# A change to a kernel

A Trainium2 kernel in raw Bass. Each change is traced through the code before it is run; then its result is given, and at the end why.

## The inputs

From the reference program:

~~~python
kernel_name = 'mk_flamingo_gated_d2_seqx_r8_b89a95'
~~~

The reference program's inputs, by name, type and shape:

~~~text
x: float32 [4, 512, 128]
ctx_1024: float32 [4, 77, 128]
g_xattn: float32 [2]
g_ffn: float32 [2]
L0_ffn_router_w: float32 [128, 64]
L0_ffn_shared_gate_w: float32 [128, 64]
L0_ffn_shared_up_w: float32 [128, 64]
L0_ffn_shared_down_w: float32 [64, 128]
L0_ffn_expert_gate_k: float32 [64, 128, 64]
L0_ffn_expert_up_k: float32 [64, 128, 64]
L0_ffn_expert_down_k: float32 [64, 64, 128]
L1_xattn_Wq: float32 [128, 128]
L1_xattn_bq: float32 [128]
L1_xattn_Wk: float32 [128, 128]
L1_xattn_bk: float32 [128]
L1_xattn_Wv: float32 [128, 128]
L1_xattn_bv: float32 [128]
L1_xattn_Wo: float32 [128, 128]
L1_xattn_bo: float32 [128]
L1_ffn_gate_w: float32 [8, 128]
L1_ffn_wg: float32 [8, 344, 128]
L1_ffn_wu: float32 [8, 344, 128]
L1_ffn_wd: float32 [8, 128, 344]
L1_ffn_swg: float32 [344, 128]
L1_ffn_swu: float32 [344, 128]
L1_ffn_swd: float32 [128, 344]
~~~

## The kernel

This version passes the check below. Parts that the changes do not touch are left out, as marked.

~~~python
from contextlib import ExitStack
import concourse.bass as bass
import concourse.mybir as mybir
from concourse.alu_op_type import AluOpType as ALU
F32 = mybir.dt.float32
F32R = mybir.dt.float32r
F16 = mybir.dt.float16
U32 = mybir.dt.uint32
I32 = mybir.dt.int32
ACT = mybir.ActivationFunctionType
AX_X = mybir.AxisListType.X
P = 128
# ... lines 13 to 16 left out
def program(nc, x, ctx_1024, g_xattn, g_ffn, r0_w, sg0, su0, sd0, eg0, eu0, ed0,
            Wq, bq, Wk, bk, Wv, bv, Wo, bo, r1_w, wg1, wu1, wd1, swg1, swu1, swd1, out):
    B, S, H = x.shape
    KEYS = ctx_1024.shape[1]
    TOK = B * S
    TILES = TOK // P
    TPB = S // P
    assert H == P and S == 512 and B == 4
    CH, CW = 15, 35
    COLS = CH * CW
    PAD = COLS - S
    HALF = (KEYS + 1) // 2
    LOWER = KEYS - HALF
    FIRST_ROWS, DIST_ROWS = 24, 40
    KROWS = 64 + DIST_ROWS
    SLOTS = HALF + CH - 1
    MEET = HALF - 1
    FIRST_SLOT = [0, 64]
    LSLOT = 64 + SLOTS + 1
# ... lines 36 to 48 left out
    CHUNKS = TOK // 512
# ... lines 50 to 63 left out
    RG = 4
    RROWS, RHEADS = P // RG, HEADS // RG
    RCOLS = RHEADS * KEYS
    RCH = -(-RCOLS // P)
    PAIR = 2
    UNITS, UPB = TILES // PAIR, TPB // PAIR
    UTOK = PAIR * P
    assert RROWS == RHEADS * HD and RCOLS <= 512 and 2 * UTOK <= 512 and 2 * RHEADS <= RROWS
    CHUNK_ROWS = [min(P, RCOLS - P * c) for c in range(RCH)]
# ... lines 73 to 81 left out
    with ctx:
# ... lines 83 to 86 left out
        bank_quad = ctx.enter_context(nc.psum_tensor("bank_quad", [P, RG, 512], F32))
        bank_pair = ctx.enter_context(nc.psum_tensor("bank_pair", [P, 2, 512], F32))
        ps = [bank_quad[:, r, :] for r in range(RG)]
        ps += [ctx.enter_context(nc.psum_tensor(f"bank{i}", [P, 512], F32)) for i in (4, 5)]
        ps += [bank_pair[:, r, :] for r in range(2)]
        scr_d = nc.dram_tensor("scr_d", (B, CH, LSLOT, CW), F32).ap()
        scr_one = nc.dram_tensor("scr_one", (TOK,), F32).ap()
        scr_w1 = nc.dram_tensor("scr_w1", (GROUPS[1], P, WIDE), F32).ap()
        scr_mask = [nc.dram_tensor("scr_mask0", (E0 // 2, B, 2, S), F32).ap(),
# ... lines 96 to 102 stand in the diff
        xn_lo = sb("xn_lo", [P, TOK], F32R)
        stat = sb("stat", [P, TILES, 6])
        mv = sb("mv", [P, TILES, 2])
# ... lines 106 to 108 left out
        ident = sb("ident", [P, P])
        ones = sb("ones", [P, P])
        gates = sb("gates", [P, 4])
        root_one = sb("root_one", [P, 1])
        tgate = sb("tgate", [P, 4])
        ctx_sb = sb("ctx_sb", [P, B, H])
# ... lines 115 to 120 left out
        TABLE = 2 + 2 * CH
        CORNER, BASE, UP_VALID, LEFT_VALID = 0, 1, 2, 2 + CH
# ... lines 123 to 127 left out
        meet_pick = sb("meet_pick", [P, 2, CH, B])
# ... lines 129 to 191 left out
        dl = view([SLOTS, CW])
# ... lines 193 to 213 left out
        yT = view([CHUNKS, 512])
# ... lines 215 to 226 left out
        s_tg = sem("gates_ready")
# ... lines 228 to 277 left out
        FF = [dict((n, sem(f"ff{f}_{n}")) for n in (
            "whi", "wlo", "gate", "up", "silu", "t", "act", "ahi", "alo", "down", "yT", "back")) for f in range(2)]
# ... lines 280 to 289 left out
        s_x = [sem(f"x_loaded{b}") for b in range(B)]
# ... lines 291 to 299 left out
        s_zero = sem("scratch_zeroed")
        s_pool = sem("pool_step")
        s_dve = sem("dve_step")
# ... lines 303 to 313 left out
        s_ct = sem("ctx_transposed")
        s_ctn = sem("ctxT_scaled")
        s_ab = sem("dist_products")
        s_aa = sem("ctx_squared_sums")
# ... lines 318 to 320 left out
        s_blank = sem("lanes_blank")
# ... lines 322 to 335 left out
        s_xa = sem("aligned_sum")
        s_upd = sem("x_updated")
# ... lines 338 to 344 left out
        def wait_low(engine, k, b):
# ... lines 346 to 348 left out
            else:
                engine.wait_ge(s_xlo, B * (k - 1) + b + 1 - pool_before - (POOL_LOW if k in (1, 2) else 0))
# ... lines 351 to 358 left out
        def logit_bank(f, b):
            E = EXPERTS[f]
            bank, col = (2 + b % 2, 0) if f == 0 else (3, b * TPB * E)
# ... lines 362 to 372 left out
        def store_dist(engine, d, b, first, last, stored):
            rows = slice(64 * d + first, 64 * d + last)
            engine.dma_start(at(scr_d[b], rows.start * CW, [[CW, last - first], [LANE + CW, CH], [1, CW]]),
                             d2[rows, b, :].rearrange("i (c w) -> i c w", w=CW)).then_inc(stored, 16)
        def load_lanes(engine, d, b, first, last, loaded):
            engine.dma_start(dl[lanes(d, b), first:last].rearrange("c s w -> c (s w)"),
                             scr_d[b, :, FIRST_SLOT[d] + first:FIRST_SLOT[d] + last].rearrange("c s w -> c (s w)")).then_inc(loaded, 16)
# ... lines 380 to 401 left out
        def load_path(engine, part, d):
# ... lines 403 to 406 left out
            for b in range(B):
                cells = pmask[row:row + last - first, b, PAD * (1 - d):PAD * (1 - d) + COLS].rearrange("i (c w) -> i c w", w=CW)
                engine.dma_start(cells, at(scr_on[d, b], at_cell, [[CW, last - first], [lane, CH], [1, CW]])).then_inc(s_path[d], 16)
# ... lines 410 to 415 left out
        def load_prep(engine, g, r0, r1):
# ... lines 417 to 421 left out
            for rows, m, src in prep_rows(r0, r1):
                engine.dma_start(prep_in[rows, j, P * m:P * (m + 1)], src).then_inc(s_pin[j], 16)
# ... lines 424 to 433 left out
        def _(sp):
            for b in range(B):
                sp.dma_start(x_res[:, TPB * b:TPB * (b + 1), :], x_t[b]).then_inc(s_x[b], 16)
# ... lines 437 to 443 left out
            sp.dma_start(bv_row[:], bv.rearrange("(o p) -> o p", o=1)).then_inc(s_aw, 16)
            sp.dma_start(bo_all[:], bo.partition_broadcast(P)).then_inc(s_aw, 16)
# ... lines 446 to 451 stand in the diff
                sp.dma_start(w_raw[k * I0 // 2:(k + 1) * I0 // 2, 0, DOWN:DOWN + P],
                             sd0[k * I0 // 2:(k + 1) * I0 // 2]).then_inc(FF_RAW[0][0], 16)
# ... lines 454 to 460 left out
                    src = ed0[32 * k:32 * (k + 1)][r].rearrange("a i h -> (a i) h")
                    sp.dma_start(w_raw[I0 * k:I0 * (k + 1), j, DOWN:DOWN + P], src).then_inc(FF_RAW[0][j], 16)
# ... lines 463 to 473 stand in the diff
                for d in range(2):
                    store_dist(sp, d, b, 0, FIRST_ROWS, s_dst[b])
# ... lines 476 to 522 left out
            sp.wait_ge(s_upd, B)
# ... lines 524 to 557 left out
            for b in range(B):
                sp.wait_ge(s_upd, 2 * B + b + 1)
                sp.dma_start(out_t[b], x_res[:, TPB * b:TPB * (b + 1), :]).then_inc(s_out, 16)
            sp.wait_ge(s_out, 16 * B)
        @block.gpsimd
        def _(pool):
            nc.gpsimd.memset(w_raw[:, 0, :], 0.0).then_inc(s_pool, 1)
            nc.gpsimd.memset(ones[:], 1.0).then_inc(s_pool, 1)
# ... lines 566 to 588 left out
            nc.gpsimd.affine_select(out=repeat_lane[:].rearrange("p (d b c) -> p d b c", d=2, b=B),
                                    in_=ones[0:32].rearrange("p (d b c) -> p d b c", d=2, b=B), compare_op=ALU.is_equal,
                                    fill=0.0, base=0, pattern=[[-16, 2], [0, B], [-1, 16]], channel_multiplier=1).then_inc(s_pool, 1)
            nc.gpsimd.affine_select(out=meet_pick[:], in_=minus_ones[:, 0:2 * CH * B].rearrange("p (d c b) -> p d c b", d=2, c=CH),
                                    compare_op=ALU.is_equal, fill=0.0, base=0,
                                    pattern=[[-64, 2], [-1, CH], [-16, B]], channel_multiplier=1).then_inc(s_pool, 1)
            for d, signs in enumerate((ones, minus_ones)):
# ... lines 596 to 598 left out
            for first, step in ((0, -1), (64, 1)):
                nc.gpsimd.affine_select(out=flip[:, first:first + 64], in_=ones[:, 0:64], compare_op=ALU.is_equal, fill=0.0,
                                        base=first - MIRROR if first else 0, pattern=[[step, 64]], channel_multiplier=1).then_inc(s_pool, 1)
            def lane_constants(rows, first, left_from):
                nc.gpsimd.affine_select(out=by_lane[rows, CORNER:CORNER + 1], in_=rst[rows, 0, 0:1], compare_op=ALU.is_ge, fill=0.0,
                                        base=-first - 1, pattern=[[0, 1]], channel_multiplier=1).then_inc(s_pool, 1)
                nc.gpsimd.iota(by_lane[rows, BASE:BASE + 1], pattern=[[0, 1]], base=-CW * first - (S - 1 if first else 0),
                               channel_multiplier=CW, allow_small_or_imprecise_dtypes=True).then_inc(s_pool, 1)
                for col, base in ((UP_VALID, first), (LEFT_VALID, left_from)):
                    nc.gpsimd.affine_select(out=by_lane[rows, col:col + CH], in_=ones[rows, 0:CH], compare_op=ALU.is_ge, fill=1e6,
                                            base=-base, pattern=[[-1, CH]], channel_multiplier=1).then_inc(s_pool, 1)
# ... lines 610 to 613 left out
            def attention_prep():
                pool.wait_ge(s_khi, 1)
                nc.gpsimd.tensor_tensor(wq_lo[:], w4[:, 0, :], wq_hi[:].bitcast(F32), ALU.subtract).then_inc(s_wql, 1)
# ... lines 617 to 622 stand in the diff
            def low(k, b):
                pool.wait_ge(s_xhi, B * k + b + 1)
                nc.gpsimd.tensor_tensor(xn_lo[:, sl(b)], xT[:, sl(b)], xn_hi[:, sl(b)].bitcast(F32),
                                        ALU.subtract).then_inc(s_xlp, 1)
            def norm(k):
                for b in range(B + 1):
                    if b < B:
                        normalise(k, b)
                    if k in (1, 2) and 1 <= b <= POOL_LOW:
                        low(k, b - 1)
            norm(0)
            pool.wait_ge(s_lc, 1)
            nc.gpsimd.tensor_scalar(lane_columns[:], lane_columns[:], lane_table[:, BASE:BASE + 1], None, ALU.add).then_inc(s_pool, 1)
# ... lines 636 to 640 left out
            def attention():
                pool.wait_ge(s_aw, 16 * 8)
                pool.wait_ge(s_tg, 1)
                nc.gpsimd.tensor_scalar(bo_all[:], bo_all[:], tgate[:, 1:2], None, ALU.mult).then_inc(s_gbo, 1)
                pool.wait_ge(s_gbo, 1)
                pool.wait_ge(s_xn, 3 * B * ND)
                for b in range(B):
                    xb = x_res[:, TPB * b:TPB * (b + 1), :]
                    nc.gpsimd.tensor_tensor(xb, xb, bo_all[:].unsqueeze(1).broadcast_to([P, TPB, P]), ALU.add).then_inc(s_bias, 1)
# ... lines 650 to 677 left out
            norm(1)
            feed_forward(0)
            norm(2)
            attention()
            norm(3)
            feed_forward(1)
        @block.scalar
        def _(act):
            def context():
                act.wait_ge(s_ct, 1)
                turned = ps[6].rearrange("p (b r) -> p b r", b=B)
                nc.scalar.activation(ctxT_neg[:, :, 0:64], turned[:, :, 0:64], ACT.Copy, scale=-2.0)
                nc.scalar.activation(ctxT_neg[:, :, 64:KROWS], turned[:, :, MIRROR - KROWS + 1:MIRROR - 64 + 1][:, :, ::-1],
                                     ACT.Copy, scale=-2.0).then_inc(s_ctn, 1)
                for first, rows in ((0, slice(0, HALF)), (HALF, slice(64, 64 + LOWER))):
                    n = rows.stop - rows.start
                    nc.scalar.activation(ctxT[:, :, first:first + n], turned[:, :, rows], ACT.Copy).then_inc(s_ctn, 1)
            def lane_tables():
                act.wait_ge(s_lt, 1)
                nc.scalar.activation(lane_table[:], ps[7][:, 0:TABLE + B], ACT.Copy).then_inc(s_lc, 1)
                nc.scalar.activation(rst[:, 0, 0:1], ps[7][:, CORNER:CORNER + 1], ACT.Copy).then_inc(s_lane, 1)
            def root(k, b):
# ... lines 700 to 705 stand in the diff
                if k == 0:
                    nc.scalar.activation(xT0[:, b, :], bank[:], ACT.Copy).then_inc(s_xhi, 1)
# ... lines 708 to 710 left out
                else:
                    if k >= 1:
                        nc.scalar.activation(xT[:, sl(b)], bank[:], ACT.Copy).then_inc(s_xT, 1)
                    nc.scalar.activation(xn_hi[:, sl(b)], bank[:], ACT.Copy).then_inc(s_xhi, 1)
            def dist_root(b):
# ... lines 716 to 719 left out
                nc.scalar.activation(droot[0:KROWS, b, :], d2[0:KROWS, b, 0:S], ACT.Sqrt).then_inc(s_act, 1)
                act.wait_ge(s_act, b + 1)
                nc.scalar.activation(droot2[0:KROWS, b, :], droot[0:KROWS, b, :], ACT.Square).then_inc(s_root, 1)
            def query(n):
                act.wait_ge(s_qp, n + 1)
                nc.scalar.activation(xn_hi[:, 512 * n:512 * (n + 1)], query_bank(n)[:], ACT.Identity,
# ... lines 726 to 731 stand in the diff
                    if b >= 1 and not (k == 0 and b == B - 1):
                        high(k, b - 1)
                    if k == 0 and b == 1:
                        lane_tables()
                    if k == 2 and b >= 2:
                        query(b - 2)
                if k == 0:
                    act.wait_ge(s_lc, 1)
                    dist_root(0)
                    high(0, B - 2)
                    dist_root(1)
                if k in (0, 2):
                    high(k, B - 1)
                if k == 2:
                    query(B - 2)
                    query(B - 1)
            act.wait_ge(s_cz, 1)
            for first, keys in CTX_PARTS:
                act.dma_start(ctx_sb[first:first + keys.stop - keys.start], ctx_1024[:, keys].rearrange("b k d -> k b d")).then_inc(s_ctx, 16)
            act.wait_ge(s_pool, 2)
            nc.scalar.activation(root_one[:], ones[:, 0:1], ACT.Sqrt)
            nc.scalar.activation(dl, ones[:, 0:CW].unsqueeze(1).broadcast_to([P, SLOTS, CW]), ACT.Copy, scale=0.0).then_inc(s_blank, 1)
            norm(0)
            for b in range(2, B):
# ... lines 756 to 761 stand in the diff
            nc.scalar.activation(kT[:], ps[4][:, 0:B * KEYS], ACT.Identity, bias=bias2[:, 1:2])
            nc.scalar.activation(kT_hi[:], ps[4][:, 0:B * KEYS], ACT.Identity, bias=bias2[:, 1:2]).then_inc(s_khi, 1)
            nc.scalar.activation(ctxT4[:], ctxT[:].unsqueeze(2).broadcast_to([P, B, RHEADS, KEYS]), ACT.Copy).then_inc(s_c4, 1)
            later_rows(act, 1)
            act.wait_ge(s_khi, 1)
            def split_first(f):
                for g in range(2):
                    act.wait_ge(FF_RAW[f][g], 16 * RAW_DMAS[f])
                    nc.scalar.activation(w_hi[:, g, :], w_raw[:, g, :], ACT.Copy).then_inc(FF[f]["whi"], 1)
            def attention_zeros():
                def zeros(tile, n):
                    flat = tile.rearrange("p (n c) -> p n c", c=P)
                    nc.scalar.activation(flat, ones[:].unsqueeze(1).broadcast_to([P, n, P]), ACT.Copy, scale=0.0).then_inc(s_az, 1)
# ... lines 775 to 777 left out
            def value_block(c, i):
                rows = slice(0, CHUNK_ROWS[c])
# ... lines 780 to 782 left out
                nc.scalar.activation(vbd[rows, :, c, :, HD * i:HD * (i + 1)],
                                     ps[1 + c][rows].rearrange("p (b r i d) -> p b r i d", b=B, r=RG, i=RHEADS)[:, :, :, i, :],
                                     ACT.Copy, scale=key_head[rows, c, HD * i:HD * i + 1]).then_inc(s_vb, 1)
            split_first(0)
            for g in range(GROUPS[1]):
# ... lines 788 to 790 left out
                nc.scalar.activation(prep_out[:, g % 2, :], ps[7][:, 0:WIDE], ACT.Copy).then_inc(s_pout, 1)
                if g == GROUPS[1] - 1 - PREP:
                    nc.scalar.activation(prep_in[:, g % PREP].rearrange("p (n c) -> p n c", c=P),
                                         ones[:].unsqueeze(1).broadcast_to([P, 3, P]), ACT.Copy, scale=0.0).then_inc(s_pzero, 1)
# ... lines 795 to 800 left out
                if 2 <= g < 2 + RHEADS:
# ... lines 802 to 809 left out
                    nc.scalar.activation(head_minus[:, h, :], ones[:, 0:KEYS], ACT.Copy,
                                         scale=minus_row[:, h:h + 1]).then_inc(s_hm, 1)
# ... lines 812 to 817 left out
            nc.scalar.activation(router[1][:], ps[6][:, 0:E1], ACT.Copy).then_inc(s_r1, 1)
# ... lines 819 to 821 left out
            def scores0(b):
                act.wait_ge(s_logit, b + 1)
                nc.scalar.activation(aff[0][:, TPB * b:TPB * (b + 1), :], logit_bank(0, b), ACT.Sigmoid).then_inc(s_score, 1)
# ... lines 825 to 827 left out
            def feed_forward(f):
                units = CHUNKS * GROUPS[f]
                def hi(u, j):
# ... lines 831 to 834 left out
                    nc.scalar.activation(act_hi[:, j, :], act_a[:, j, :], ACT.Copy).then_inc(FF[f]["ahi"], 1)
                def unit(g, k, j, load=None):
                    u = CHUNKS * g + k
                    if k == SPLIT_AT and load is not None:
                        act.wait_ge(FF[f]["down"], CHUNKS * g)
                        act.wait_ge(FF_RAW[f][1 - j], load)
                        nc.scalar.activation(w_hi[:, 1 - j, :], w_raw[:, 1 - j, :], ACT.Copy).then_inc(FF[f]["whi"], 1)
# ... lines 842 to 858 left out
                        for k in range(CHUNKS):
                            unit(BODY * t + PEEL + i, k, (PEEL + i) % 2, raw_loaded(f, PEEL + i + 1) + raw_loaded(f, 0) * (BODY // 2) * t)
# ... lines 861 to 870 stand in the diff
                    rows = slice(0, CHUNK_ROWS[c])
                    act.wait_ge(s_sT, n + 1)
                    if u >= 1:
                        act.wait_ge(s_av, n - RCH + 1)
                    nc.scalar.activation(expT[rows, c], bank_quad[rows, :, 0:UTOK], ACT.Exp, scale=float(HD) ** -0.5).then_inc(s_exp, 1)
                def copy_sums(u):
# ... lines 877 to 879 left out
                    nc.scalar.activation(av_sums[:, u % 2].rearrange("p d t -> p (d t)"), ps[4][:], ACT.Copy).then_inc(s_nd, 1)
                def copy_most(u):
# ... lines 882 to 884 left out
                    nc.scalar.activation(mostT[:, u % 2, :], ps[5][:, UTOK:2 * UTOK], ACT.Copy).then_inc(s_mc, 1)
# ... lines 886 to 910 left out
        def _(pe):
            pe.wait_ge(s_ctx, 16 * len(CTX_PARTS))
            pe.wait_ge(s_pool, 3)
            for b in range(B):
                mm = nc.tensor.transpose(ps[6][:, P * b:P * (b + 1)], ctx_sb[:, b, :], ident[:])
            mm.then_inc(s_ct, 1)
            def tables():
                pe.wait_ge(s_pool, 26)
                nc.tensor.matmul(ps[7][:, 0:TABLE], repeat_lane[:], by_lane[:], start=True, stop=True)
                pe.wait_ge(s_aa, 1)
                nc.tensor.matmul(ps[7][:, TABLE:TABLE + B], flip[:], aa[:], start=True, stop=True).then_inc(s_lt, 1)
            def turn(k, b):
                if b >= 2 and k in (1, 2):
                    pe.wait_ge(s_xhi, B * k + b - 1)
                for q in range(TPB):
                    t = TPB * b + q
                    if q < ND:
                        pe.wait_ge(s_xn, (B * k + b) * ND + q + 1)
                    else:
                        pe.wait_ge(s_xnp, (B * k + b) * (TPB - ND) + q - ND + 1)
                    mm = nc.tensor.transpose(turn_bank(k, b)[:, P * q:P * (q + 1)], xn[:, t, :], ident[:])
                mm.then_inc(s_xt, 1)
                if k == 0 and b == 0:
                    tables()
            def norm(k, after=None):
                for b in range(B):
                    turn(k, b)
                    if after is not None and b >= 1:
# ... lines 939 to 944 stand in the diff
                if b == B - 1:
                    pe.wait_ge(s_lane, 1)
# ... lines 947 to 950 left out
                nc.tensor.matmul(top, ones[:, 0:64], sq[:, b % 2, :], start=False, stop=True)
                nc.tensor.matmul(bottom, ones[:, 0:DIST_ROWS], sq[:, b % 2, ::-1], start=False, stop=True).then_inc(s_ab, 1)
            norm(0, distances)
# ... lines 954 to 957 left out
            def project_values(c, b):
                pe.wait_ge(s_c4, 1)
                pe.wait_ge(s_sq, B)
                rows = CHUNK_ROWS[c]
                out_b = ps[1 + c][0:rows, P * b:P * (b + 1)]
                keys = ctxT4[:, b].rearrange("p i k -> p (i k)")[:, P * c:P * c + rows]
                nc.tensor.matmul(out_b, keys, w4[:, 2, :], start=True, stop=False)
                nc.tensor.matmul(out_b, ones[0:1, 0:rows], bv_row[:], start=False, stop=True).then_inc(s_vp, 1)
            def meet(c):
# ... lines 967 to 969 left out
                nc.tensor.matmul(sums[:, first:first + n], meet_pick[:, 0, c, :], rst[:, MEET + c + 1, 1:1 + n],
                                 start=c == 0, stop=False, skip_group_check=True)
                nc.tensor.matmul(sums[:, S - first - n:S - first], meet_pick[:, 1, c, :], mst[:, (MEET + c) % MST, 0:n][:, ::-1],
                                 start=False, stop=c == CH - 1, skip_group_check=True).then_inc(s_meet, 1)
            loads = [0] * PREP
            for g in range(GROUPS[1]):
# ... lines 976 to 981 left out
                for m in range(3):
                    mm = nc.tensor.transpose(ps[7][:, P * m:P * (m + 1)], prep_in[:, j, P * m:P * (m + 1)], ident[:])
                mm.then_inc(s_pt, 1)
# ... lines 985 to 993 left out
            pe.wait_ge(s_ctn, 3)
            nc.tensor.transpose(ps[6][:, 0:E1], router1_rows[:], ident[0:E1, 0:E1]).then_inc(s_rt, 1)
# ... lines 996 to 1008 stand in the diff
                nc.tensor.matmul(out, w_l, x_h, start=False, stop=False)
                return nc.tensor.matmul(out, w_h, x_l, start=False, stop=stop)
# ... lines 1011 to 1017 left out
            def logits(f, b):
# ... lines 1019 to 1021 left out
                for q in range(TPB):
                    tok = slice(S * b + P * q, S * b + P * (q + 1))
                    mm = nc.tensor.matmul(logit_bank(f, b)[:, q, :], xT[:, tok], router[f][:], start=True, stop=True)
                mm.then_inc(s_logit, 1)
            def project(u):
# ... lines 1027 to 1029 left out
                for t in range(PAIR):
                    mm = nc.tensor.matmul(ps[5][:, P * t:P * (t + 1)], avT[:, u % 2, P * t:P * (t + 1)], w4[:, 3, :],
                                          start=True, stop=True)
                mm.then_inc(s_wo, 1)
            def attention():
# ... lines 1035 to 1038 left out
                def scores(j):
# ... lines 1040 to 1044 left out
                    for n, (q_all, k_all) in enumerate(((xn_hi, kbd_hi), (xn_lo, kbd_hi), (xn_hi, kbd_lo))):
                        for r in range(2):
                            rows = group(2 * half + r)
                            mm = nc.tensor.matmul(score_bank(j)[:, r, 0:RCOLS], q_all[rows, tok],
                                                  k_all[rows, b].rearrange("p h k -> p (h k)"), start=n == 0, stop=n == 2)
                    mm.then_inc(s_sc, 1)
                def max_back(u):
                    pe.wait_ge(s_msp, u + 1)
                    for t in range(PAIR):
                        mm = nc.tensor.transpose(ps[5][:, UTOK + P * t:UTOK + P * (t + 1)],
                                                 most_split[:, u % 2, t].bitcast(F32), ident[:])
                    mm.then_inc(s_mt, 1)
                def scores_by_key(u, c):
# ... lines 1058 to 1065 left out
                    for m, (k_all, q_all) in enumerate(((kbd_hi, xn_hi), (kbd_hi, xn_lo), (kbd_lo, xn_hi), (head_minus, mostT))):
                        if m == RG - 1 and c == 0:
                            pe.wait_ge(s_mc, u + 1)
                        for r in range(RG):
                            rows = group(r)
                            keys = k_all[rows] if k_all is head_minus else k_all[rows, b]
                            right = mostT[rows, u % 2] if q_all is mostT else q_all[rows, tok]
                            mm = nc.tensor.matmul(bank_quad[0:rows_out, r, 0:UTOK],
                                                  keys.rearrange("p h k -> p (h k)")[:, P * c:P * c + rows_out], right,
                                                  start=m == 0, stop=m == 3)
                    mm.then_inc(s_sT, 1)
                def values(u, c):
# ... lines 1078 to 1081 left out
                    for d in range(2):
                        for r in range(RG):
                            w = vbd[:, b, c, r, :] if d == 0 else key_head[:, c, :]
                            mm = nc.tensor.matmul(ps[4][group(r), UTOK * d:UTOK * (d + 1)], w, expT[:, c, r, :],
                                                  start=c == 0 and d == 0, stop=c == RCH - 1, skip_group_check=True)
                    mm.then_inc(s_av, 1)
# ... lines 1088 to 1121 left out
            def feed_forward(f):
# ... lines 1123 to 1188 left out
                def back(n):
                    if n == 0:
# ... lines 1191 to 1199 stand in the diff
                down(units - 1, 3, 0)
                for n in range(1, CHUNKS):
                    back(n)
            feed_forward(0)
            norm(2, query)
# ... lines 1205 to 1207 left out
        def _(dve):
            steps = [0]
            def done(ins):
                steps[0] += 1
                ins.then_inc(s_dve, 1)
                return steps[0]
# ... lines 1214 to 1217 left out
            def rsqrt(b, part):
                tiles = slice(TPB * b, TPB * (b + 1))
                if part == 0:
                    dve.wait_ge(s_st, TPB * (b + 1))
                    for t in range(TILES)[tiles]:
                        done(nc.vector.bn_aggr(mv[:, t, :], stat[:, t, :]))
                    settle()
                    done(nc.vector.tensor_scalar(veps[:, tiles], mv[:, tiles, 1], LN_EPS, None, ALU.add))
                    settle()
                    done(nc.vector.tensor_scalar(rstd[:, 0, tiles].bitcast(I32), veps[:, tiles].bitcast(I32), -0.5, ROOT_OVER,
                                                 ALU.mult, ALU.add))
                else:
                    settle()
                    done(nc.vector.tensor_tensor(rstd[:, 1, tiles], rstd[:, 0, tiles], rstd[:, 0, tiles], ALU.mult))
                    settle()
                    done(nc.vector.scalar_tensor_tensor(rstd[:, 2, tiles], rstd[:, 1, tiles], -0.5, veps[:, tiles],
                                                        ALU.mult, ALU.mult))
                    settle()
                    last = nc.vector.scalar_tensor_tensor(rstd[:, 3 if part == 3 else 0, tiles], rstd[:, 2, tiles], 1.5,
                                                          rstd[:, 0, tiles], ALU.add, ALU.mult)
                    if part == 3:
                        last.then_inc(s_rstd, 1)
                    else:
# ... lines 1241 to 1246 stand in the diff
            def low(k, b):
# ... lines 1248 to 1261 stand in the diff
                    new, old = slice(TPB * b, TPB * (b + 1)), slice(TPB * p, TPB * (p + 1))
                    if b < B:
                        ready(b)
                    if p >= 0:
# ... lines 1266 to 1281 stand in the diff
                                                                 ALU.mult, ALU.mult))
                    if b < B:
                        after(st)
                        for t in range(TILES)[new]:
                            ag = done(nc.vector.bn_aggr(mv[:, t, :], stat[:, t, :]))
                    if p >= 0:
                        after(r2)
                        nc.vector.scalar_tensor_tensor(rstd[:, 3, old], rstd[:, 2, old], 1.5, rstd[:, 0, old],
                                                       ALU.add, ALU.mult).then_inc(s_rstd, 1)
                    if b < B:
                        after(ag)
                        nc.vector.tensor_scalar(veps[:, new], mv[:, new, 1], LN_EPS, None, ALU.add).then_inc(s_bn, 1)
# ... lines 1294 to 1297 left out
                    if k in (1, 2) and p > POOL_LOW:
# ... lines 1299 to 1306 left out
            def context():
# ... lines 1308 to 1310 left out
                nc.vector.tensor_reduce(aa[:], aasq[:], AX_X, ALU.add).then_inc(s_aa, 1)
            def loaded(b):
                dve.wait_ge(s_x[b], 16)
            nc.vector.memset(ctx_sb[:], 0.0).then_inc(s_cz, 1)
            norm(0, loaded)
            settle()
            def corrected(b):
                dve.wait_ge(s_root, b + 1)
                rows = slice(0, KROWS)
# ... lines 1320 to 1325 left out
                nc.vector.tensor_tensor(d2[rows, b, 0:S], d2[rows, b, 0:S], droot[rows, b, :], ALU.add).then_inc(s_dist, 1)
# ... lines 1327 to 1329 left out
            nc.vector.tensor_reduce(rowmask[:], headmask[:].rearrange("p (r h) -> p h r", h=RHEADS), AX_X, ALU.add).then_inc(s_rm, 1)
# ... lines 1331 to 1334 left out
            nc.vector.tensor_reduce(minus_row[:], minus_sum[:].rearrange("p r h -> p h r"), AX_X, ALU.add).then_inc(s_rm, 1)
# ... lines 1336 to 1352 left out
            for s in range(SLOTS):
# ... lines 1354 to 1370 left out
                nc.vector.tensor_tensor_scan(cur[:, 1:CW + 1], mst[:, s % MST, :], dl[:, s, :], cur[:, 0:1],
                                             ALU.min, ALU.add).then_inc(s_scan, 1)
# ... lines 1373 to 1376 left out
            dve.wait_ge(s_scan, SLOTS)
# ... lines 1378 to 1384 left out
            def meeting():
                dve.wait_ge(s_meet, CH)
# ... lines 1387 to 1391 left out
                dve.wait_ge(s_steps, SLOTS)
                thresholds(SLOTS - AHEAD, SLOTS)
                dve.wait_ge(s_pool, POOL_CONST)
                dve.wait_ge(s_mrep, 1)
                done(nc.vector.tensor_scalar(qex[:, SLOTS, :], lane_columns[:], ps[0][:, 0:1], None, ALU.is_le))
                settle()
            back = list(range(1, 16)) + [15] + list(range(17, 32)) + [31]
            meeting()
            for k in range(SLOTS):
                slot = SLOTS - 1 - k
                if k >= 1:
                    dve.wait_ge(s_exit, k)
                nc.vector.stream_shuffle(qex[:, slot, CW:CW + 1], qex[:, slot + 1, 0:1], back)
                nc.vector.tensor_tensor(pair[:, slot, :], qex[:, slot + 1, 0:CW], qex[:, slot + 1, 1:CW + 1],
                                        ALU.add).then_inc(s_pair, 1)
                dve.wait_ge(s_pair, k + 1)
                nc.vector.tensor_tensor_scan(qex[:, slot, 0:CW][:, ::-1], pair[:, slot, :][:, ::-1], thr[:, slot, :][:, ::-1],
                                             qex[:, slot, CW:CW + 1], ALU.add, ALU.is_gt).then_inc(s_exit, 1)
# ... lines 1410 to 1413 left out
            dve.wait_ge(s_exit, SLOTS)
            for g in range((SLOTS - 2) // PIECE, len(PIECES)):
                entries(g)
# ... lines 1417 to 1430 stand in the diff
                for t in range(TILES)[tiles]:
                    best = done(nc.vector.max(top8[:, t, :], aff[0][:, t, :]))
                after(best)
                total = done(nc.vector.tensor_reduce(rsum[:, 0, tiles], top8[:, tiles, :], AX_X, ALU.add))
# ... lines 1435 to 1437 left out
                total = done(nc.vector.tensor_scalar(rsum[:, 1, tiles], rsum[:, 0, tiles], 1e-9, None, ALU.add))
# ... lines 1439 to 1444 left out
            def route1(part, step):
                E = E1
# ... lines 1447 to 1450 left out
                def by_tile(col):
                    return rsum[:, col, tiles].unsqueeze(2).broadcast_to([P, n, E])
# ... lines 1453 to 1493 left out
            def attention():
# ... lines 1495 to 1501 left out
                def split_most(u):
# ... lines 1503 to 1508 left out
                    rows = most_split[:, u % 2].rearrange("p t (r a h) -> p t r a h", r=RG, h=RHEADS)
                    nc.vector.tensor_copy(rows[:, :, :, 0, :], all_heads).then_inc(s_mhi, 1)
# ... lines 1511 to 1519 left out
                def normalise_heads(u):
# ... lines 1521 to 1523 left out
                    nc.vector.tensor_tensor(avT[:, u % 2, :], av_sums[:, u % 2, 0], rden[:], ALU.mult).then_inc(s_nrm, 1)
# ... lines 1525 to 1593 left out
            def feed_forward(f):
# ... lines 1595 to 1598 left out
                def unit(g, k, j, half, last=False):
# ... lines 1600 to 1606 left out
                    if isinstance(g, int) and g < SHARED[f]:
                        if not early:
                            dve.wait_ge(FF[f]["alo"], u - 1)
                        nc.vector.tensor_tensor(act_a[:, i, :], act_s[:, i, :], ps[6 + i][:], ALU.mult).then_inc(FF[f]["act"], 1)
                        return
                    nc.vector.tensor_tensor(ps[6 + i][:], act_s[:, i, :], ps[6 + i][:], ALU.mult).then_inc(FF[f]["t"], 1)
# ... lines 1613 to 1619 left out
                    nc.vector.tensor_tensor(act_a[:, i, :], ps[6 + i][:], mask[:, j, 512 * k:512 * (k + 1)],
                                            ALU.mult).then_inc(FF[f]["act"], 1)
# ... lines 1622 to 1639 left out
                        for k in range(CHUNKS):
                            unit(BODY * t + PEEL + i, k, (PEEL + i) % 2, BODY // 2 * t + (PEEL + i) // 2)
# ... lines 1642 to 1654 stand in the diff
          "L1_xattn_Wo", "L1_xattn_bo", "L1_ffn_gate_w", "L1_ffn_wg", "L1_ffn_wu", "L1_ffn_wd",
          "L1_ffn_swg", "L1_ffn_swu", "L1_ffn_swd"]
# ... lines 1657 to 1672 left out
~~~

## The check

Each version is built for the chip and then run in the instruction-level simulator with its race detector on. The run must end, and the outputs must be finite and agree with the reference within bounds. A version can fail by a data race, a semaphore race, a deadlock, NaN or inf, wrong values, a read of memory that it has not written, or a refusal by the build. The simulator fills memory that was never written with NaN and refuses most reads of bytes that still belong to an earlier tile.

## Change 1, to the kernel above

~~~diff
--- before.py
+++ after.py
@@ -96,7 +96,7 @@
                     nc.dram_tensor("scr_mask1", (E1, TOK), F32).ap()]
         scr_on = nc.dram_tensor("scr_on", (2, B, CH + 1, SLOTS, CW), F32).ap()
         ND = TPB - 1
-        POOL_LOW = 2
+        POOL_LOW = 3
         x_res = sb("x_res", [P, TILES, H])
         xn = sb("xn", [P, TILES, H])
         xn_hi = sb("xn_hi", [P, TOK], F32R)
@@ -446,6 +446,11 @@
             sp.dma_start(router1_rows[:], r1_w).then_inc(s_rw[1], 16)
             sp.wait_ge(s_pool, 2)
             sp.dma_start(scr_one.rearrange("(p c) -> p c", c=P), ones[0:TOK // P, :]).then_inc(s_one, 16)
+            sp.wait_ge(s_blank, 1)
+            for first in range(0, LSLOT, SLOTS):
+                n = min(SLOTS, LSLOT - first)
+                sp.dma_start(scr_d[:, :, first:first + n].rearrange("b c s w -> (b c) (s w)"),
+                             dl[0:B * CH, 0:n].rearrange("p s w -> p (s w)")).then_inc(s_zero, 16)
             sp.dma_start(w_raw[:, 0, 0:I0], sg0).then_inc(FF_RAW[0][0], 16)
             sp.dma_start(w_raw[:, 0, UP:UP + I0], su0).then_inc(FF_RAW[0][0], 16)
             for k in range(2):
@@ -463,11 +468,6 @@
             raw0(1, 1)
             for g in range(PREP):
                 load_prep(sp, g, *prep_span(g))
-            sp.wait_ge(s_blank, 1)
-            for first in range(0, LSLOT, SLOTS):
-                n = min(SLOTS, LSLOT - first)
-                sp.dma_start(scr_d[:, :, first:first + n].rearrange("b c s w -> (b c) (s w)"),
-                             dl[0:B * CH, 0:n].rearrange("p s w -> p (s w)")).then_inc(s_zero, 16)
             sp.wait_ge(s_zero, 16 * -(-LSLOT // SLOTS))
             for b in range(B):
                 sp.wait_ge(s_dist, b + 1)
@@ -617,6 +617,8 @@
                 nc.gpsimd.tensor_tensor(kT_lo[:], kT[:], kT_hi[:].bitcast(F32), ALU.subtract).then_inc(s_klo, 1)
             def normalise(k, b):
                 pool.wait_ge(s_rstd, B * k + b + 1)
+                if k in (1, 2):
+                    pool.wait_ge(s_upd, B * (k - 1) + b + 1)
                 for t in range(TPB * b + ND, TPB * (b + 1)):
                     nc.gpsimd.tensor_scalar(xn[:, t, :], x_res[:, t, :], mv[:, t, 0:1], rstd[:, 3, t:t + 1],
                                             ALU.subtract, ALU.mult).then_inc(s_xnp, 1)
@@ -700,6 +702,13 @@
                 act.wait_ge(s_bn, B * k + b + 1)
                 tiles = slice(TPB * b, TPB * (b + 1))
                 nc.scalar.activation(std[:, tiles], veps[:, tiles], ACT.Sqrt).then_inc(s_std, 1)
+            def keep_sum(k, b):
+                if k == 1:
+                    act.wait_ge(s_xa, b + 1)
+                else:
+                    act.wait_ge(FF[0]["back"], b + 1)
+                nc.scalar.activation(x_res[:, TPB * b:TPB * (b + 1), :].rearrange("p q h -> p (q h)"), ps[4 + b][:],
+                                     ACT.Copy).then_inc(s_upd, 1)
             def high(k, b):
                 act.wait_ge(s_xt, B * k + b + 1)
                 bank = turn_bank(k, b)
@@ -726,6 +735,8 @@
                                      bias=bias2[:, 0:1]).then_inc(s_qhi, 1)
             def norm(k):
                 for b in range(B):
+                    if k in (1, 2):
+                        keep_sum(k, b)
                     root(k, b)
                     if k == 0 and b == 0:
                         context()
@@ -756,6 +767,10 @@
                 dist_root(b)
             act.wait_ge(s_gate, 32)
             nc.scalar.activation(tgate[:], gates[:], ACT.Tanh).then_inc(s_tg, 1)
+            act.wait_ge(s_tg, 1)
+            act.wait_ge(s_ct, 1)
+            act.wait_ge(s_aa, 1)
+            nc.scalar.activation(ctx_sb[:], ctx_sb[:], ACT.Copy, scale=tgate[:, 0:1]).then_inc(s_tg, 1)
             act.wait_ge(s_aw, 16 * 8)
             nc.scalar.activation(wq_hi[:], w4[:, 0, :], ACT.Copy)
             act.wait_ge(s_kp, 1)
@@ -861,10 +876,12 @@
                 for g in range(GROUPS[f] - REST, GROUPS[f]):
                     for k in range(CHUNKS):
                         unit(g, k, g % 2, raw_loaded(f, g + 1) if g + 1 < GROUPS[f] else None)
+                if f == 0:
+                    nc.scalar.activation(root_one[:], ones[:, 0:1], ACT.Sqrt)
                 hi(units - 1, 1)
                 for n in range(CHUNKS):
                     act.wait_ge(FF[f]["down"], units - CHUNKS + n + 1)
-                    nc.scalar.activation(yT[:, n, :], ps[n][:], ACT.Copy).then_inc(FF[f]["yT"], 1)
+                    nc.scalar.activation(yT[:, n, :], ps[n][:], ACT.Copy, scale=tgate[:, 2:3] if f == 0 else 1.0).then_inc(FF[f]["yT"], 1)
             def attention():
                 def exp(u, c):
                     n = RCH * u + c
@@ -939,6 +956,9 @@
                         after(b - 1)
                 if after is not None:
                     after(B - 1)
+            def residual(b):
+                nc.tensor.matmul(ps[4 + b][:], ident[:], x_res[:, TPB * b:TPB * (b + 1), :].rearrange("p q h -> p (q h)"),
+                                 start=True, stop=False, skip_group_check=True)
             def distances(b):
                 pe.wait_ge(s_ctn, 1 if b == 0 else 3)
                 pe.wait_ge(s_xhi, b + 1)
@@ -996,13 +1016,17 @@
             pe.wait_ge(s_khi, 1)
             pe.wait_ge(s_vb, len(CHUNK_HEADS))
             pe.wait_ge(s_r1, 1)
+            pe.wait_ge(s_tg, 2)
+            for b in range(B):
+                pe.wait_ge(s_x[b], 16)
+                residual(b)
             for d in range(2):
                 pe.wait_ge(s_path[d], 16 * B * len(ON_PARTS))
             rows = slice(0, 64 + LOWER)
             for b in range(B):
                 for q in range(TPB):
                     mm = nc.tensor.matmul(ps[4 + b][:, P * q:P * (q + 1)], pmask[rows, b, PAD + P * q:PAD + P * (q + 1)],
-                                          ctx_sb[rows, b, :], start=True, stop=True)
+                                          ctx_sb[rows, b, :], start=False, stop=True, skip_group_check=True)
                 mm.then_inc(s_xa, 1)
             def three_pass(out, w_h, w_l, x_h, x_l, start=True, stop=True):
                 nc.tensor.matmul(out, w_h, x_h, start=start, stop=False)
@@ -1191,9 +1215,16 @@
                         pe.wait_ge(FF[f]["silu"], units)
                     if n == 2:
                         pe.wait_ge(FF[f]["act"], units)
+                    if f == 0:
+                        residual(n)
                     pe.wait_ge(FF[f]["yT"], n + 1)
                     for q in range(4):
-                        mm = nc.tensor.transpose(ps[4 + n][:, P * q:P * (q + 1)], yT[:, n, P * q:P * (q + 1)], ident[:])
+                        y_tile = yT[:, n, P * q:P * (q + 1)]
+                        if f == 0:
+                            mm = nc.tensor.matmul(ps[4 + n][:, P * q:P * (q + 1)], y_tile, ident[:], start=False, stop=True,
+                                                  skip_group_check=True)
+                        else:
+                            mm = nc.tensor.transpose(ps[4 + n][:, P * q:P * (q + 1)], y_tile, ident[:])
                     mm.then_inc(FF[f]["back"], 1)
                 down(units - 2, 2, 0)
                 back(0)
@@ -1241,6 +1272,8 @@
                         done(last)
             def normalise(k, b):
                 dve.wait_ge(s_rstd, B * k + b + 1)
+                if k in (1, 2):
+                    dve.wait_ge(s_upd, B * (k - 1) + b + 1)
                 for t in range(TPB * b, TPB * b + ND):
                     nc.vector.tensor_scalar(xn[:, t, :], x_res[:, t, :], mv[:, t, 0:1], rstd[:, 3, t:t + 1],
                                             ALU.subtract, ALU.mult).then_inc(s_xn, 1)
@@ -1248,14 +1281,13 @@
                 dve.wait_ge(s_xhi, B * k + b + 1)
                 nc.vector.tensor_tensor(xn_lo[:, sl(b)], xT[:, sl(b)], xn_hi[:, sl(b)].bitcast(F32),
                                         ALU.subtract).then_inc(s_xlo, 1)
-            def update(n, col):
-                xb = x_res[:, TPB * n:TPB * (n + 1), :].rearrange("p q h -> p (q h)")
-                nc.vector.scalar_tensor_tensor(xb, ps[4 + n][:], tgate[:, col:col + 1], xb, ALU.mult, ALU.add).then_inc(s_upd, 1)
             def query(n):
                 dve.wait_ge(s_qhi, n + 1)
                 tok = slice(512 * n, 512 * (n + 1))
                 nc.vector.scalar_tensor_tensor(xn_lo[:, tok], query_bank(n)[:], bias2[:, 0:1], xn_hi[:, tok].bitcast(F32),
                                                ALU.add, ALU.subtract).then_inc(s_qlo, 1)
+            def tile_of(k, t):
+                return ps[4 + t // TPB][:, P * (t % TPB):P * (t % TPB + 1)] if k in (1, 2) else x_res[:, t, :]
             def norm(k, ready):
                 for b in range(B + 1):
                     p = b - 1
@@ -1266,16 +1298,14 @@
                         dve.wait_ge(s_std, B * k + p + 1)
                         r0 = done(nc.vector.reciprocal(rstd[:, 0, old], std[:, old]))
                     if b < B:
-                        if k in (1, 2):
-                            dve.wait_ge(s_upd, B * (k - 1) + b + 1)
                         for t in range(TPB * b, TPB * b + 2):
-                            st = done(nc.vector.bn_stats(stat[:, t, :], x_res[:, t, :]))
+                            st = done(nc.vector.bn_stats(stat[:, t, :], tile_of(k, t)))
                     if p >= 0:
                         after(r0)
                         r1 = done(nc.vector.tensor_tensor(rstd[:, 1, old], rstd[:, 0, old], rstd[:, 0, old], ALU.mult))
                     if b < B:
                         for t in range(TPB * b + 2, TPB * (b + 1)):
-                            st = done(nc.vector.bn_stats(stat[:, t, :], x_res[:, t, :]))
+                            st = done(nc.vector.bn_stats(stat[:, t, :], tile_of(k, t)))
                     if p >= 0:
                         after(r1)
                         r2 = done(nc.vector.scalar_tensor_tensor(rstd[:, 2, old], rstd[:, 1, old], -0.5, veps[:, old],
@@ -1417,14 +1447,10 @@
             dve.wait_ge(s_ent, len(PIECES))
             cells(nc.vector, len(PIECES) - 1, s_on_last)
             first_lo(0)
-            def add_aligned(b):
+            def aligned(b):
                 dve.wait_ge(s_xa, b + 1)
-                update(b, 0)
-            def add_ffn(f):
-                def add(n):
-                    dve.wait_ge(FF[f]["back"], n + 1)
-                    update(n, 2 + f)
-                return add
+            def fed_forward(b):
+                dve.wait_ge(FF[0]["back"], b + 1)
             def route0(b):
                 tiles = slice(TPB * b, TPB * (b + 1))
                 dve.wait_ge(s_score, b + 1)
@@ -1642,13 +1668,15 @@
                 for g in range(GROUPS[f] - REST, GROUPS[f]):
                     for k in range(CHUNKS):
                         unit(g, k, g % 2, g // 2, last=g == GROUPS[f] - 1)
-            norm(1, add_aligned)
+            norm(1, aligned)
             feed_forward(0)
-            norm(2, add_ffn(0))
+            norm(2, fed_forward)
             attention()
             feed_forward(1)
             for n in range(CHUNKS):
-                add_ffn(1)(n)
+                dve.wait_ge(FF[1]["back"], n + 1)
+                xb = x_res[:, TPB * n:TPB * (n + 1), :].rearrange("p q h -> p (q h)")
+                nc.vector.scalar_tensor_tensor(xb, ps[4 + n][:], tgate[:, 3:4], xb, ALU.mult, ALU.add).then_inc(s_upd, 1)
 INPUTS = ["x", "ctx_1024", "g_xattn", "g_ffn", "L0_ffn_router_w", "L0_ffn_shared_gate_w", "L0_ffn_shared_up_w",
           "L0_ffn_shared_down_w", "L0_ffn_expert_gate_k", "L0_ffn_expert_up_k", "L0_ffn_expert_down_k",
           "L1_xattn_Wq", "L1_xattn_bq", "L1_xattn_Wk", "L1_xattn_bk", "L1_xattn_Wv", "L1_xattn_bv",
~~~

### Trace

1. Hunks in order.
- POOL_LOW goes 2→3, touching `s_xlp` and `s_xlo` counts.
- The scr_d zeroing on SP moves up (`s_blank`, `s_zero`, dl).
- Pool `normalise` gains a wait on `s_upd`.
- New ACT `keep_sum` copies ps[4+b] to x_res and increments `s_upd`; `norm` calls it for k=1,2.
- ACT scales ctx_sb by tgate[:,0:1] and increments `s_tg` to 2.
- The end of ACT's feed_forward gets a Sqrt into root_one and a yT scale by tgate[:,2:3].
- PE gains `residual(b)`, writing ps[4+b] from ident and x_res with start=True. The pmask products and, for f=0, the yT returns become start=False matmuls.
- DVE `normalise` waits on `s_upd`; `update` goes; bn_stats reads `tile_of` from banks 4–7; the ready functions only wait; the final update is written inline.

2. Does POOL_LOW=3 keep its counts? Pool `low(k, b-1)` runs at b=1,2,3, so batches 0,1,2 give three `s_xlp` per norm. On DVE `p > POOL_LOW` becomes p>3, never true since p≤3. The batch 3 call lies in left-out lines. The printed formula for k=1, b=3, with pool_before taken as 0, asks for 4-0-3=1. For k=2, with 3 before, it asks 8-3-3=2. One DVE low per norm meets both. Pool at b=3 issues normalise(k,3) before low(k,2), and turn(k,3) waits on high of batch 1 only, so no cycle forms. The definition of pool_before is left out.

3. Can SP stall at the moved `sp.wait_ge(s_blank, 1)`? ACT increments it after `s_cz` (DVE's first memset) and `s_pool` ≥2 (Pool's first two memsets). Neither needs later SP work, and the x loads were issued earlier. The number of `s_zero` increments is unchanged, and `sp.wait_ge(s_zero, ...)` still stands before store_dist. The weight DMAs are only later. Closed.

4. Is ctx_sb scaled before its unscaled readers finish? PE transposes it and increments `s_ct`; DVE's squared sums end in `s_aa`. ACT waits on both, and also on `s_tg` 1, so Tanh has landed before tgate is read as a scale. Both were reached earlier: context() needs `s_ct`, lane_tables needs `s_lt`, which PE sends after `s_aa`. No hang follows. Pool's `wait_ge(s_tg, 1)` is met by Tanh only, because the second increment follows a wait on the first. PE waits for 2 before using scaled rows. A [P,1] scale on Copy is already used by value_block and is legal.

5. PE residual for layer 0. x_res is loaded under `s_x[b]`, which PE waits on. Banks: kT's read of ps[4] is covered by `s_khi`, the router read of ps[6] by `s_r1`, and the ps[7] prep copies precede that on ACT. ps[5] has no printed user here after the distance phase, and the bank of `sums` in meet is left out. Residual(b) writes 512 columns with first_mm; all four banks are written before the first pmask product. Then q=0..3 add at 0,128,256,384. By the Trainium skill's PSUM page, a matmul without first_mm adds where the bit is set; the 128-partition, 512-column residual set every bit. The result is x + pmaskᵀ·(tanh·ctx), the old value with the gate moved into ctx.

6. Layer 0 feed-forward return. `residual(n)` moves ahead of the yT wait, so the bank's earlier readers need checking. n=1 follows silu ≥ units, n=2 follows act ≥ units, and n=3 inherits these on the same queue. The n=0 wait line is left out; its transposes to ps[4] formerly also stood behind yT 1. x_res at that point is the layer 0 sum: DVE's normalise(1,b) waited `s_upd` b+1, PE turn waited on `s_xn`, so ACT's write landed. yT [H, 128 tokens] as lhsT with ident gives [tokens, H], the shape the transpose gave. The gate is constant over partitions, so scaling rows of yT by tgate[:,2:3] equals the former per-token scale. For f=1, scale 1.0 and tgate[:,3:4] at the end keep the old value.

7. x_res rewritten by keep_sum. At k=1, b=0, ACT waits `s_xa` 1; PE's residual read precedes that, and the k=0 normalises on Pool and DVE precede it through turn. At k=2 `back` b+1 follows the residual read of that batch. Readers afterwards, Pool and DVE normalise, wait on `s_upd` B*(k-1)+b+1: 1..4, then 5..8. Pool's bias add runs after `s_xn` 3*B*ND, whose DVE work waited on 8. SP's out DMA needs 2B+b+1=9..12, from DVE, which had already waited for 8; ACT and DVE increments cannot be confused.

8. Does SP's `wait_ge(s_upd, B)` lose an order? It formerly implied DVE progress. Now it implies `s_xa`, which implies `s_path`, whose data comes from DVE's last cells. first_lo(0), for one, falls outside that chain. What SP loads next is left out.

9. Hang through keep_sum? ACT norm(1): keep_sum(0), root(0), keep_sum(1), root(1), high(0), ... All `s_xa` are issued by PE before its turns, so keep_sum never needs high. For k=2, all four backs precede norm(2) on PE, and need only yT, which ACT issues before norm(2). DVE at b waits `s_std` of b-1, which ACT sends after `s_bn` b-1. The order advances.

10. Bank reuse after the sums. Turn(k,b) waits on `s_xn`, which follows both DVE bn_stats (through `s_rstd`) and ACT's copy (through `s_upd`). So after turn(k,3), the sums in banks 4–7 have no pending readers. Which banks turn and query use is left out.

11. Do ACT and DVE share a bank at once? Yes: `act.wait_ge(s_xa, b + 1)` and `dve.wait_ge(s_xa, b + 1)` release ACT's Copy of ps[4+b] and DVE's bn_stats of the same bank together, and nothing orders them. Same pair under `back` at k=2. The PSUM page counts reads against reads as a collision on silicon, with wrong reader data. In the check's terms both are reads of bytes that no one is writing; values cannot differ by order. A race detector that compares conflicting accesses finds nothing; one that models bank × quadrant would object. The Trainium skill does not say which the simulator does. This suspicion stays open.

12. Other operands. bn_stats takes one PSUM tensor and writes SBUF, legal. keep_sum is PSUM to SBUF. root_one is never read in printed lines. tgate[:,3:4] on DVE is ordered through `s_tg` 2 → `s_xa`.

13. Weighing. Counts, gates, accumulation bits and x_res hazards close. The riskiest new access is the simultaneous ACT and DVE read of ps[4+b]. Its data is fixed by `mm.then_inc(s_xa, 1)` and `mm.then_inc(FF[f]["back"], 1)`, and later writers are held by `s_xn`. If the detector treats two reads of one bank as a conflict, that is the first fault, at norm(1), b=0. A pass is the likelier forecast, with that bank conflict as the main alternative.

Verdict before the run: it passes the check (chance of passing: 62 in 100).

### Result

The version failed with a data race.

~~~text
PsumBankConflict: PSUM bank conflict (core 0): Activation READ(bank4) and the earlier DVE READ(bank4) both use PSUM bank 6, partitions 0-31, and nothing orders them: the earlier instruction is DVE instruction #547 and engine Activation is only synchronized with DVE instructions through #541.
Prior Instruction I-5672 : DVE BNStats out=[dt.float32@stat_set+18:[[96, 128], [1, 6]]] in=[dt.float32@bank4_set+384:[[512, 128], [1, 128]]]  update:S[dve_step]++1
Current Instruction I-1285 : ACT Activation wait:S[aligned_sum]>=1 out=[dt.float32@x_res_set:[[2048, 128], [1, 512]]] in=[dt.float32@bank4_set:[[512, 128], [1, 512]], 0, 1, 0] func=ActivationFunctionType.Copy  update:S[x_updated]++1
~~~

## Trying a fix

Step 11 found it: ACT I-1285, released by `aligned_sum`>=1, reads tensor bank4, PSUM bank 6, unordered with DVE #547, I-5672; ACT covers DVE only through #541. Calling `root` first supplies `s_bn` without another semaphore, and cures the same pair at k=2.

~~~diff
--- before.py
+++ after.py
@@ -736,7 +736,7 @@
             def norm(k):
                 for b in range(B):
+                    root(k, b)
                     if k in (1, 2):
                         keep_sum(k, b)
-                    root(k, b)
                     if k == 0 and b == 0:
                         context()
~~~

`root` waits for `s_bn` B*k+b+1, which DVE sends after `after(st)` and `after(ag)`, so all four bn_stats of the batch have finished before ACT reads its bank. DVE needs `s_upd` only in `normalise`, after that batch's `s_bn`, so no cycle forms and counts stay. The remaining risk is a hidden second fault: left-out turn or query banks, the wait before `residual(0)`, or SP's loads behind `s_upd`. A pass is likelier. Chance of passing: 72 in 100.

The patched version passed the check.

The pass confirms that waiting for `s_bn` before `keep_sum` removes the conflict; the patched version was not run on a chip. The patch cures the fault. It gives up the overlap of ACT's copy with DVE's statistics and also waits for `bn_aggr` and `veps`. The k=2 swap was not tested alone. The argument for the patch takes `after` as a wait for the step that it is given; its definition and the place where DVE's `norm` calls `normalise` are in left-out lines. The forecast lists "the wait before `residual(0)`" as left out, but line 1191 prints it: `pe.wait_ge(FF[f]["silu"], units)`.

## Why change 1 failed

The deciding rule, on the Trainium skill's PSUM page, is that two engines on one bank and quadrant need an order, reads included. Before the change DVE alone read these banks here, in `update`.

A chip could be harmed too if the two reads overlap in time: that page reports an error and mostly wrong data for the readers. This kernel was not run on a chip.

The trace in hindsight. Step 11 found the exact pair, then weighed it too lightly: "In the check's terms both are reads of bytes that no one is writing; values cannot differ by order." By the PSUM page, colliding readers mostly get wrong data. The doubt about whether the detector models banks should have weighed against a pass.

Step 13 ranked the pass above this open fault. It rightly placed the fault, should the detector object, at norm(1), b=0.

Step 9 followed ACT's order as `keep_sum` and then `root`, and asked only whether it could hang. The wait that the two readers lacked was already in `root`, one call too late. The patched version swaps the calls.

The wait arithmetic of steps 2 and 7 recounts correctly, step 2 on its stated values of `pool_before`.

Step 6 is wrong that "The n=0 wait line is left out". Line 1191, under `if n == 0:`, is the first line of its hunk: `pe.wait_ge(FF[f]["silu"], units)`. So n=0 takes that wait itself and n=1 inherits it by queue order. Step 9's "need only yT" also passes over the waits of `back` on `silu` and `act`. Neither slip bears on the reported fault.

To carry over. When a change lets ScalarE and VectorE both read one PSUM bank, look for something that orders the two readers; waiting for the same producer does not. Unordered reads of one bank and quadrant by two engines are a conflict even when nobody writes.
